# A change to a kernel

A Trainium2 kernel in raw Bass. Each change is traced through the code before it is run; then its result is given, and at the end why.

## The inputs

The reference program's inputs, by name, type and shape:

~~~text
x: float32 [32, 64, 512]
ctx_4096: float32 [32, 64, 512]
g_xattn: float32 [1]
g_ffn: float32 [1]
L0_xattn_Wq: float32 [4096, 512]
L0_xattn_Wk: float32 [1024, 512]
L0_xattn_Wv: float32 [1024, 512]
L0_xattn_Wd: float32 [512, 4096]
L0_ffn_qweight: int32 [512, 384]
L0_ffn_weight_scale: float32 [512, 1]
L0_ffn_weight_zero_point: float32 [512, 1]
L0_ffn_bias: float32 [512]
~~~

## The kernel

This version passes the check below. Parts that the changes do not touch are left out, as marked.

~~~python
from contextlib import ExitStack
import concourse.bass as bass
# ... lines 3 to 8 stand in the diff
AX = mybir.AxisListType
P = 128
B, S, D = 32, 64, 512
HEADS, GROUPS, DK = 32, 8, 128
HPG = HEADS // GROUPS
KC = D // P
TOKENS = B * S
BT = 512
BLOCKS = TOKENS // BT
TILES = BT // P
BPB = BT // S
PAIRS = HPG // 2
HI, LO = 0, 1
# ... lines 22 to 39 stand in the diff
        def sb(name, shape, dt=F32):
            return stack.enter_context(nc.sbuf_tensor(name, shape, dt))
        def bank(name):
            return stack.enter_context(nc.psum_tensor(name, [P, BT], F32))
        def sem(name):
            return stack.enter_context(nc.semaphore(name))
        xacc = sb("xacc", [P, BLOCKS * TILES, D])
        xT = sb("xT", [P, 2, KC, TOKENS], F16)
        cT = sb("cT", [P, 2, KC, TOKENS], F16)
        raw_q = sb("raw_q", [P, HPG, KC, DK])
        raw_k = sb("raw_k", [P, KC, DK])
        raw_v = sb("raw_v", [P, KC, DK])
        raw_d = sb("raw_d", [P, HPG, D])
        wq = sb("wq", [P, 2, HPG, KC, DK], F16)
        wk = sb("wk", [P, 2, KC, DK], F16)
        wv = sb("wv", [P, 2, KC, DK], F16)
# ... lines 56 to 65 left out
        c_raw = shared[:, :].rearrange("p (s n) -> p s n", s=2)
# ... lines 67 to 74 left out
        ident = sb("ident", [P, P], F16)
# ... lines 76 to 78 left out
        row_inv = sb("row_inv", [P, PAIRS, BPB])
# ... lines 80 to 110 stand in the diff
        av = [bank("av0"), bank("av1")]
        ps = bank("ps")
        pp = bank("pp")
        x0_ld = [sem(f"x0_ld{i}") for i in range(TILES)]
        x_ld = [sem(f"x_ld{i}") for i in range(BLOCKS)]
        c_ld = [sem(f"c_ld{i}") for i in range(BLOCKS)]
        g_ld = sem("g_ld")
        wq0_ld = [sem(f"wq0_ld{i}") for i in range(HPG)]
        wq_ld = sem("wq_ld")
        wkv_ld = sem("wkv_ld")
        wd_ld = sem("wd_ld")
# ... lines 122 to 124 left out
        const_0 = sem("const_0")
# ... lines 126 to 138 stand in the diff
        f_ok = sem("f_ok")
        wq_hi, wq_lo = sem("wq_hi"), sem("wq_lo")
# ... lines 141 to 155 stand in the diff
        k_mm, k_hi, k_lo = sem("k_mm"), sem("k_hi"), sem("k_lo")
# ... lines 157 to 174 left out
        def wait(eng, s, count):
            if not isinstance(count, int) or count > 0:
                eng.wait_ge(s, count)
# ... lines 178 to 185 left out
        def following(g, tb):
# ... lines 187 to 192 stand in the diff
            return (BLOCKS + tb - 1) * TILES if last and tb > 0 else None
        def ffn_bank(t):
            return (py if t < TILES else pa)[t % 2]
        def toks(tb):
            return slice(tb * BT, (tb + 1) * BT)
        block = stack.enter_context(nc.Block())
        @block.sync
        def _(sp):
            def load_x(tb):
# ... lines 202 to 209 stand in the diff
                             wqT[g].rearrange("p (h k n) -> p h k n", h=HPG, k=KC)).then_inc(wq_ld, 16)
            def load_kv(g):
                sp.dma_start(raw_k[:, :, :], wkT[g].rearrange("p (k n) -> p k n", k=KC)).then_inc(wkv_ld, 16)
                sp.dma_start(raw_v[:, :, :], wvT[g].rearrange("p (k n) -> p k n", k=KC)).then_inc(wkv_ld, 16)
            def load_d(g):
                sp.dma_start(raw_d[:, :, :], wdT[g].rearrange("p (h n) -> p h n", h=HPG)).then_inc(wd_ld, 16)
            def duplicate_v(m, par):
                sp.wait_ge(v_hi, m + 1)
                sp.wait_ge(v_lo, m + 1)
                for half in range(2):
                    for src in range(2):
                        sp.dma_start(v_dup[half * S:(half + 1) * S, par, src::2, :, :],
                                     v_nat[src * S:(src + 1) * S, :, :, :]).then_inc(v_dup_ld[par], 16)
            for t in range(TILES):
                sp.dma_start(xacc[:, t, :], x[t]).then_inc(x0_ld[t], 16)
# ... lines 225 to 237 stand in the diff
            duplicate_v(0, 0)
            load_ctx(3)
            def step(g, tb, first, last):
                _, tbm, m = following(g, tb)
                if not last and tb == 0:
# ... lines 243 to 246 left out
                    sp.wait_ge(wv_hi, g + 1)
                    sp.wait_ge(wv_lo, g + 1)
                    load_q(g + 1)
                    load_kv(g + 1)
                    sp.wait_ge(wd_hi, 4 * (g + 1))
# ... lines 252 to 259 stand in the diff
                    sp.dma_start(ff_rows[:, BIAS_ROW, :], bias.partition_broadcast(P)).then_inc(ff_ld, 16)
                if not (last and tb == BLOCKS - 1):
                    duplicate_v(m, tbm % 2)
# ... lines 263 to 269 left out
            groups(sp, step)
            for tb in range(BLOCKS):
                store(tb)
            sp.wait_ge(stored, 16 * BLOCKS * TILES)
        @block.gpsimd
# ... lines 275 to 281 stand in the diff
                pool.wait_ge(const_ok, half + 1)
# ... lines 283 to 300 stand in the diff
                pool.wait_ge(x_hi, t + 1)
                pool.tensor_tensor(xh[:, t % SLOTS, LO, :], xn[:, t % SLOTS, :], xh[:, t % SLOTS, HI, :],
# ... lines 303 to 309 stand in the diff
                    ins.then_inc(rs_ok, 1)
                    pool.wait_ge(rs_ok, count)
                for i in range(3):
                    y = rs[:, i, :]
                    chained(pool.tensor_tensor(rs_t[:, :], y, y, ALU.mult))
                    chained(pool.tensor_tensor(rs_t[:, :], rs_t[:, :], half_var[:, :], ALU.mult))
                    chained(pool.tensor_scalar(rs_t[:, :], rs_t[:, :], 1.5, 1.0 if i < 2 else XN_SCALE,
                                               ALU.add, ALU.mult))
                    chained(pool.tensor_tensor(rs[:, i + 1, :] if i < 2 else rstd[:, :], rs_t[:, :], y, ALU.mult))
            def residual(t):
# ... lines 320 to 322 left out
                pool.tensor_tensor(xacc[:, t, :], xacc[:, t, :], ff_rows[:, BIAS_ROW, :], ALU.add).then_inc(xb_ok, 1)
            def ffn_add(t):
                pool.wait_ge(xr_ok, t + 1)
# ... lines 326 to 358 stand in the diff
                        ffn_add(t)
                if ln is not None:
                    ln_rstd(ln // TILES)
                    if last and tb == BLOCKS - 1:
                        for t in range(TILES, 2 * TILES):
# ... lines 364 to 373 stand in the diff
                            ln_rstd(2 * BLOCKS - 1)
# ... lines 375 to 381 left out
        def _(act):
            def split_ctx(tb, chunks=range(KC)):
                if 0 in chunks:
                    act.wait_ge(c_ld[tb], 16)
                    act.wait_ge(c_mul_ok, tb + 1)
# ... lines 387 to 396 stand in the diff
                act.wait_ge(w_mul_ok, count)
                act.activation(wk[:, HI, :, :], raw_k[:, :, :], ACT.Copy, scale=w_mul[:, 1:2]).then_inc(wk_hi, 1)
            def split_wv(g):
                act.activation(wv[:, HI, :, :], raw_v[:, :, :], ACT.Copy, scale=w_mul[:, 2:3]).then_inc(wv_hi, 1)
# ... lines 401 to 404 left out
            def q_part(m, h):
                act.wait_ge(q_mm, 4 * m + h + 1)
                act.activation(q[:, HI, :, h, :], pa[h % 2][:, :].rearrange("p (b s) -> p b s", b=BPB), ACT.Copy,
                               scale=Q_SCALE).then_inc(q_hi, 1)
            def k_part(m):
                act.wait_ge(k_mm, m + 1)
                act.activation(k[:, HI, :], pa[0][:, :], ACT.Copy, scale=K_SCALE).then_inc(k_hi, 1)
            def v_part(m, par):
                act.wait_ge(v_mm, m + 1)
                wait(act, v_dup_ld[1 - par], 32 * (m + par))
                act.activation(v_nat[:, :, HI, :], pa[1][:, :].rearrange("p (t n) -> p t n", t=TILES), ACT.Copy,
                               scale=K_SCALE).then_inc(v_hi, 1)
# ... lines 417 to 437 left out
            def av_part(n, j):
                act.wait_ge(av_mm, 4 * n + j + 1)
                for bb in range(2):
                    at = (2 * j + bb) * S
                    last = act.activation(att[:, HI, :, at:at + S],
# ... lines 443 to 474 stand in the diff
            def step(g, tb, first, last):
                n = 4 * g + tb
                gm, tbm, m = following(g, tb)
                ahead = not (last and tb == BLOCKS - 1)
                reweigh = tb == 2 and not last
                ln = ln_tiles(tb, first, last)
# ... lines 481 to 503 left out
                if ahead:
                    k_part(m)
                p_transposed(n, 1)
                av_part(n, 0)
# ... lines 508 to 518 stand in the diff
                    ln_out(ln)
                    ln_hi(ln + SLOTS, last)
# ... lines 521 to 530 left out
            ln_hi(t0 + SLOTS, True)
            for t in range(1, TILES):
# ... lines 533 to 590 stand in the diff
                dve.tensor_scalar(f_y[:, cols], c_pow[:, cols], w_now[:, 1:2], tgy[:, 0:1],
                                  ALU.mult, ALU.mult).then_inc(f_ok, 1)
                dve.wait_ge(f_ok, count)
            def lo_part(out, in0, scale, hi, done):
                dve.scalar_tensor_tensor(out=out, in0=in0, scalar=scale, in1=hi,
                                         op0=ALU.mult, op1=ALU.subtract).then_inc(done, 1)
            def split_wq(g, h):
                dve.wait_ge(wq_hi, 4 * g + h + 1)
                lo_part(wq[:, LO, h, :, :], raw_q[:, h, :, :], w_mul[:, 0:1], wq[:, HI, h, :, :], wq_lo)
            def split_wk(g):
                dve.wait_ge(wk_hi, g + 1)
                lo_part(wk[:, LO, :, :], raw_k[:, :, :], w_mul[:, 1:2], wk[:, HI, :, :], wk_lo)
            def split_wv(g):
                dve.wait_ge(wv_hi, g + 1)
                lo_part(wv[:, LO, :, :], raw_v[:, :, :], w_mul[:, 2:3], wv[:, HI, :, :], wv_lo)
# ... lines 606 to 609 left out
            def q_part(m, h):
                dve.wait_ge(q_hi, 4 * m + h + 1)
                lo_part(q[:, LO, :, h, :], pa[h % 2][:, :].rearrange("p (b s) -> p b s", b=BPB), Q_SCALE,
                        q[:, HI, :, h, :], q_lo)
            def k_part(m):
                dve.wait_ge(k_hi, m + 1)
                lo_part(k[:, LO, :], pa[0][:, :], K_SCALE, k[:, HI, :], k_lo)
            def v_part(m):
                dve.wait_ge(v_hi, m + 1)
                lo_part(v_nat[:, :, LO, :], pa[1][:, :].rearrange("p (t n) -> p t n", t=TILES), K_SCALE,
                        v_nat[:, :, HI, :], v_lo)
# ... lines 621 to 644 left out
            def av_part(n, j):
                dve.wait_ge(av_hi, 4 * n + j + 1)
                for bb in range(2):
                    at = (2 * j + bb) * S
                    last = dve.scalar_tensor_tensor(
# ... lines 650 to 666 left out
            def ln_stats(tb, second):
                call = tb + (BLOCKS if second else 0)
# ... lines 669 to 672 left out
                dve.tensor_scalar(var_e[:, :], mv[:, :, 1], LN_EPS, None, ALU.add).then_inc(seed_ok, 1)
                dve.tensor_scalar(half_var[:, :], mv[:, :, 1], LN_EPS, -0.5, ALU.add, ALU.mult).then_inc(seed_ok, 1)
                dve.wait_ge(seed_ok, 4 * call + 2)
                dve.tensor_scalar(rs_bits[:, :], var_e[:, :].bitcast(I32), 1, None,
                                  ALU.logical_shift_right).then_inc(seed_ok, 1)
# ... lines 678 to 695 stand in the diff
                word, shift = ((0, 0), (0, 6), (1, 0), (2, 0))[j]
                dve.tensor_scalar(xn[:, j % 2, :].bitcast(I32), ff_raw[:, word, :], shift, 63,
                                  ALU.logical_shift_right, ALU.bitwise_and).then_inc(ffw_int, 1)
# ... lines 699 to 709 left out
            def ffn_zero(t):
                dve.wait_ge(xb_ok, t + 1)
                dve.wait_ge(x_hi, BLOCKS * TILES + t + 1)
                dve.scalar_tensor_tensor(out=xacc[:, t, :], in0=ff_rows[:, ZERO_ROW, :], scalar=x_sum[:, t:t + 1],
                                         in1=xacc[:, t, :], op0=ALU.mult, op1=ALU.add).then_inc(xr_ok, 1)
            def ffn_scaled(t):
                wait(dve, out_pool, t - len(xs) + 1)
# ... lines 717 to 725 stand in the diff
                dve.tensor_tensor(xacc[:, t, :], xacc[:, t, :], xs[t % len(xs)], ALU.add).then_inc(out_dve, 1)
# ... lines 727 to 771 stand in the diff
            def step(g, tb, first, last):
                n = 4 * g + tb
                gm, tbm, m = following(g, tb)
                ahead = not (last and tb == BLOCKS - 1)
                reweigh = tb == 2 and not last
                ln = ln_tiles(tb, first, last)
                final = last and tb == BLOCKS - 1
# ... lines 779 to 784 stand in the diff
                scores(n, tb, 0)
                if first and tb in (1, 2):
                    ctx_scale(tb + 1)
                if first and tb < 2:
# ... lines 789 to 792 left out
                    ffn_scaled(1)
# ... lines 794 to 799 stand in the diff
                if ahead:
                    q_part(m, 1)
# ... lines 802 to 804 left out
                    ffn_scaled(3)
# ... lines 806 to 820 stand in the diff
                    ffn_scaled(4)
# ... lines 822 to 837 left out
                for j in range(TILES):
# ... lines 839 to 843 left out
                    if ln is not None and j == 0:
                        for t in range(SLOTS):
# ... lines 846 to 859 stand in the diff
                            split_wq(g + 1, 2 * j + 1)
                        elif j == 2:
                            split_wk(g + 1)
                            split_wv(g + 1)
# ... lines 864 to 892 left out
        def _(pe):
# ... lines 894 to 902 left out
            def q_unit(gm, tbm, m, h, in_first):
                pe.wait_ge(wq_hi, 4 * gm + h + 1)
                pe.wait_ge(wq_lo, 4 * gm + h + 1)
                if h == 0:
                    if in_first:
                        pe.wait_ge(xT_ok, TILES * (tbm + 1))
                    wait(pe, k_hi, m)
                    wait(pe, k_lo, m)
                elif h == 1:
                    wait(pe, v_hi, m)
                    wait(pe, v_lo, m)
                else:
                    pe.wait_ge(q_hi, 4 * m + h - 1)
                    pe.wait_ge(q_lo, 4 * m + h - 1)
                product(pa[h % 2][:, :], lambda a, i: wq[:, a, h, i, :], lambda b, i: xT[:, b, i, toks(tbm)],
                        KC).then_inc(q_mm, 1)
            def k_unit(gm, tbm, m, in_first):
                pe.wait_ge(wk_hi, gm + 1)
                pe.wait_ge(wk_lo, gm + 1)
                pe.wait_ge(q_hi, 4 * m + 3)
                pe.wait_ge(q_lo, 4 * m + 3)
# ... lines 924 to 930 stand in the diff
                if 0 in tiles:
                    pe.wait_ge(wv_hi, gm + 1)
# ... lines 933 to 941 left out
            def score_unit(n, p):
# ... lines 943 to 948 left out
                for b in range(BPB):
                    for a, c in PASSES:
                        last = pe.matmul(ps[:, b * S:(b + 1) * S],
                                         q[:, a, b, 2 * p:2 * p + 2, :].rearrange("p e s -> p (e s)"),
# ... lines 953 to 962 stand in the diff
                                        pr[:, p, b, :, :].rearrange("p c s -> p (c s)"), ident[:, :])
                last.then_inc(pT_mm, 1)
# ... lines 965 to 977 left out
            def y_unit(g, n, j):
# ... lines 979 to 983 left out
                wait(pe, y_ok, 4 * n + j - 1)
                product(py[j % 2][:, :], lambda a, h: att[:, a, h, j * P:(j + 1) * P],
# ... lines 986 to 992 stand in the diff
                bank16 = av[t % 2][:, :].bitcast(F16)
                for c in (HI, LO):
                    for i in range(KC):
                        if t < BLOCKS * TILES:
                            part = xh[:, t % SLOTS, c, i * P:(i + 1) * P]
                        else:
                            part = xh[:, t % SLOTS, c, :].rearrange("p (i j) -> p j i", j=KC)[:, i, :]
# ... lines 1000 to 1002 left out
            def ffn_unit(t, n):
# ... lines 1004 to 1013 left out
                if t not in (TILES, TILES + 1):
                    wait(pe, f_scaled, t - 1)
                for i in range(KC):
                    for a in (HI, LO):
# ... lines 1018 to 1034 stand in the diff
                ahead = not (last and tb == BLOCKS - 1)
# ... lines 1036 to 1041 stand in the diff
                    ffn_unit(1, n)
# ... lines 1043 to 1048 stand in the diff
                if final:
# ... lines 1050 to 1052 left out
                if ahead:
# ... lines 1054 to 1060 stand in the diff
                    k_unit(gm, tbm, m, in_first)
                p_transpose(n, 1)
# ... lines 1063 to 1129 left out
~~~

## The check

Each version is built for the chip and then run in the instruction-level simulator with its race detector on. The run must end, and the outputs must be finite and agree with the reference within bounds. A version can fail by a data race, a semaphore race, a deadlock, NaN or inf, wrong values, a read of memory that it has not written, or a refusal by the build. The simulator fills memory that was never written with NaN and refuses most reads of bytes that still belong to an earlier tile.

## Change 1, to the kernel above

~~~diff
--- before.py
+++ after.py
@@ -3,6 +3,7 @@
 from concourse import mybir
 F32 = mybir.dt.float32
 F16 = mybir.dt.float16
+BF16 = mybir.dt.bfloat16
 I32 = mybir.dt.int32
 ALU = mybir.AluOpType
 ACT = mybir.ActivationFunctionType
@@ -22,18 +23,21 @@
 PASSES = ((HI, HI), (HI, LO), (LO, HI))
 SLOTS = 3
 FFN_POOL_TILES = BLOCKS * TILES - 3
-WARM_UP = 16
+DVE_LO = (2, 3, 28, 29, 30, 31)
+C0_DVE = (2, 3)
+WARM_UP = (4, 8)
 LN_EPS = 1e-5
 XN_SCALE = 2.0 ** 8
-W_SCALE = 2.0 ** 12
-Q_SCALE = 2.0 ** -15
-K_SCALE = 2.0 ** -20
+W_BOUND = 2.0 ** 15
+Q_SCALE = 2.0 ** -12
+K_SCALE = 2.0 ** -15
 P_SCALE = 2.0 ** 10
 AV_SCALE = 2.0 ** -10
-SCORE_UNSCALE = 1.0 / (XN_SCALE * W_SCALE * Q_SCALE * W_SCALE * W_SCALE * K_SCALE) * DK ** -0.5
-Y_UNSCALE = 1.0 / (W_SCALE * W_SCALE * K_SCALE * W_SCALE)
+SCORE_UNSCALE = 1.0 / (XN_SCALE * W_BOUND * Q_SCALE * W_BOUND * W_BOUND * K_SCALE) * DK ** -0.5
+Y_UNSCALE = 1.0 / (W_BOUND * W_BOUND * K_SCALE * W_BOUND)
 MASKED = -3.0e38
-EXPONENT = 0x7F800000
+BOUND_BITS = float(65 << 23)
+FACTOR_BITS = float(204 << 23)
 RSQRT_MAGIC = 0x5F3759DF
 def build(nc, x, ctxT, wqT, wkT, wvT, wdT, g_x, g_f, qw, w_scale, w_zero, bias, out):
     with ExitStack() as stack:
@@ -80,31 +84,30 @@
         gates = sb("gates", [P, 2])
         tg = sb("tg", [P, 2])
         tgy = sb("tgy", [P, 1])
-        head_max = sb("head_max", [P, HPG])
-        w_max = sb("w_max", [P, 4])
-        w_all = sb("w_all", [P, 4])
-        w_grd = sb("w_grd", [P, 4])
-        w_pow = sb("w_pow", [P, 4])
-        w_inv = sb("w_inv", [P, 4])
-        w_mul = sb("w_mul", [P, 4])
+        ones = sb("ones", [P, 1])
+        junk = sb("junk", [P, 2 * D], BF16)
+        w_ss = sb("w_ss", [P, 6])
+        w_exp = sb("w_exp", [P, 4], I32)
+        w_two = sb("w_two", [P, 2, 4])
+        w_pow, w_mul = w_two[:, 0, :], w_two[:, 1, :]
         w_prod = sb("w_prod", [P, 2])
         w_now = sb("w_now", [P, 2])
         f_score = sb("f_score", [P, BLOCKS])
         f_y = sb("f_y", [P, BLOCKS])
-        c_max = sb("c_max", [P, BLOCKS])
-        c_all = sb("c_all", [P, BLOCKS])
-        c_grd = sb("c_grd", [P, BLOCKS])
-        c_pow = sb("c_pow", [P, BLOCKS])
-        c_inv = sb("c_inv", [P, BLOCKS])
-        c_mul = sb("c_mul", [P, BLOCKS])
+        c_ss = sb("c_ss", [P, 2 * BLOCKS])
+        c_exp = sb("c_exp", [P, BLOCKS], I32)
+        c_two = sb("c_two", [P, 2, BLOCKS])
+        c_pow, c_mul = c_two[:, 0, :], c_two[:, 1, :]
         bn = sb("bn", [P, TILES, 6])
         mv = sb("mv", [P, TILES, 2])
-        var_e = sb("var_e", [P, TILES])
-        half_var = sb("half_var", [P, TILES])
+        ln_small = sb("ln_small", [P, 5, TILES])
+        var_e = ln_small[:, 0, :]
+        half_var = ln_small[:, 1, :]
         rs_bits = sb("rs_bits", [P, TILES], I32)
         rs = sb("rs", [P, 3, TILES])
-        rs_t = sb("rs_t", [P, TILES])
-        rstd = sb("rstd", [P, TILES])
+        rs_t = ln_small[:, 2, :]
+        rs_u = ln_small[:, 3, :]
+        rstd = ln_small[:, 4, :]
         x_sum = sb("x_sum", [P, BLOCKS * TILES])
         pa = [bank("pa0"), bank("pa1")]
         py = [bank("py0"), bank("py1")]
@@ -126,13 +129,10 @@
         const_ok = sem("const_ok")
         tanh_ok = sem("tanh_ok")
         tgy_ok = sem("tgy_ok")
-        head_max_ok = sem("head_max_ok")
-        w_max_ok = sem("w_max_ok")
-        w_max_seen = sem("w_max_seen")
-        w_red_ok = sem("w_red_ok")
-        w_grd_ok = sem("w_grd_ok")
+        w_ss_ok = sem("w_ss_ok")
+        w_nm = sem("w_nm")
+        w_exp_ok = sem("w_exp_ok")
         w_pow_ok = sem("w_pow_ok")
-        w_inv_ok = sem("w_inv_ok")
         w_mul_ok = sem("w_mul_ok")
         w_prod_ok = sem("w_prod_ok")
         w_now_ok = sem("w_now_ok")
@@ -141,15 +141,15 @@
         wk_hi, wk_lo = sem("wk_hi"), sem("wk_lo")
         wv_hi, wv_lo = sem("wv_hi"), sem("wv_lo")
         wd_hi, wd_lo = sem("wd_hi"), sem("wd_lo")
-        c_max_ok, c_red_ok, c_grd_ok, c_pow_ok, c_inv_ok, c_mul_ok = [
-            sem(s) for s in ("c_max_ok", "c_red_ok", "c_grd_ok", "c_pow_ok", "c_inv_ok", "c_mul_ok")]
-        c_hi, c_scaled, c_lo = sem("c_hi"), sem("c_scaled"), sem("c_lo")
+        c_ss_ok, c_nm, c_exp_ok, c_pow_ok, c_mul_ok = [
+            sem(s) for s in ("c_ss_ok", "c_nm", "c_exp_ok", "c_pow_ok", "c_mul_ok")]
+        c_hi, c_scaled, c_lo, c0_lo = sem("c_hi"), sem("c_scaled"), sem("c_lo"), sem("c0_lo")
         bn_ok = sem("bn_ok")
         mv_ok = sem("mv_ok")
         seed_ok = sem("seed_ok")
-        rs_ok = sem("rs_ok")
+        rs_ok, rs0_ok = sem("rs_ok"), sem("rs0_ok")
         xn_ok = sem("xn_ok")
-        x_hi, x_lo = sem("x_hi"), sem("x_lo")
+        x_hi, x_lo, xd_lo = sem("x_hi"), sem("x_lo"), sem("xd_lo")
         xT_mm = sem("xT_mm")
         xT_ok = sem("xT_ok")
         q_mm, q_hi, q_lo = sem("q_mm"), sem("q_hi"), sem("q_lo")
@@ -187,6 +187,15 @@
             return (g, tb + 1, 4 * g + tb + 1) if tb + 1 < BLOCKS else (g + 1, 0, 4 * g + BLOCKS)
         def scales(g):
             return g + 3
+        def squares(g):
+            return 6 * (g + 1)
+        def wait_x_lo(eng, t):
+            if t in DVE_LO:
+                eng.wait_ge(xd_lo, DVE_LO.index(t) + 1)
+            elif t >= 0:
+                eng.wait_ge(x_lo, t + 1 - sum(u < t for u in DVE_LO))
+        def c_pool(tb, kc):
+            return KC * tb + kc + 1 - (len(C0_DVE) if tb > 0 else 0)
         def ln_tiles(tb, first, last):
             if first and tb < 2:
                 return (tb + 2) * TILES
@@ -202,8 +211,10 @@
                 sp.dma_start(xacc[:, tb * TILES:(tb + 1) * TILES, :],
                              x[tb * TILES:(tb + 1) * TILES].rearrange("t p d -> p t d")).then_inc(x_ld[tb], 16)
             def load_ctx(tb):
-                wait(sp, c_scaled, KC * (tb - 1))
-                wait(sp, c_lo, KC * (tb - 1))
+                if tb > 1:
+                    sp.wait_ge(c_hi, KC * (tb - 1))
+                    sp.wait_ge(c_lo, c_pool(tb - 2, KC - 1 - (len(C0_DVE) if tb == 2 else 0)))
+                    sp.wait_ge(c0_lo, len(C0_DVE))
                 sp.dma_start(c_raw[:, tb % 2, :], ctxT[tb]).then_inc(c_ld[tb], 16)
             def load_q(g):
                 sp.dma_start(raw_q[:, :, :, :],
@@ -225,13 +236,13 @@
             for h in range(HPG):
                 sp.dma_start(raw_q[:, h, :, :],
                              wqT[0][:, h * D:(h + 1) * D].rearrange("p (k n) -> p k n", k=KC)).then_inc(wq0_ld[h], 16)
-            load_x(1)
             load_ctx(0)
             load_kv(0)
+            load_x(1)
+            load_ctx(1)
             load_d(0)
             sp.dma_start(gates[:, 0:1], g_x.partition_broadcast(P)).then_inc(g_ld, 16)
             sp.dma_start(gates[:, 1:2], g_f.partition_broadcast(P)).then_inc(g_ld, 16)
-            load_ctx(1)
             load_x(2)
             load_x(3)
             load_ctx(2)
@@ -252,8 +263,8 @@
                     sp.wait_ge(wd_lo, 4 * (g + 1))
                     load_d(g + 1)
                 if last and tb == 0:
-                    sp.wait_ge(c_scaled, KC * BLOCKS)
-                    sp.wait_ge(c_lo, KC * BLOCKS)
+                    sp.wait_ge(c_hi, KC * BLOCKS)
+                    sp.wait_ge(c_lo, c_pool(BLOCKS - 1, KC - 1))
                     sp.dma_start(ff_raw, qw.rearrange("c p n -> p c n")).then_inc(ff_ld, 16)
                     sp.dma_start(ff_rows[:, ZERO_ROW, :], w_zero.partition_broadcast(P)).then_inc(ff_ld, 16)
                     sp.dma_start(ff_rows[:, SCALE_ROW, :], w_scale.partition_broadcast(P)).then_inc(ff_ld, 16)
@@ -275,7 +286,8 @@
         def _(pool):
             pool.memset(ident[:, :], 0.0).then_inc(const_0, 1)
             pool.memset(mask[:, :, :], 0.0).then_inc(const_0, 1)
-            pool.wait_ge(const_0, 2)
+            pool.memset(ones[:, :], 1.0).then_inc(const_0, 1)
+            pool.wait_ge(const_0, 3)
             pool.affine_select(out=ident[:, :], in_=ident[:, :], compare_op=ALU.not_equal, fill=1.0, base=0,
                                pattern=[[-1, P]], channel_multiplier=1).then_inc(const_ok, 1)
             for half in range(2):
@@ -283,18 +295,9 @@
                 rows = mask[half * S:(half + 1) * S, 0, :]
                 pool.affine_select(out=rows, in_=rows, compare_op=ALU.is_ge, fill=MASKED, base=0,
                                    pattern=[[-1, S]], channel_multiplier=1).then_inc(const_ok, 1)
-            def reduce_ctx(tb):
-                pool.wait_ge(c_max_ok, tb + 1)
-                pool.partition_all_reduce(c_all[:, tb:tb + 1], c_max[:, tb:tb + 1], P,
-                                          bass.bass_isa.ReduceOp.max).then_inc(c_red_ok, 1)
-            def reduce_w(maxima, cols):
-                pool.wait_ge(w_max_ok, maxima)
-                pool.sem_inc(w_max_seen, 1)
-                pool.partition_all_reduce(w_all[:, cols], w_max[:, cols], P,
-                                          bass.bass_isa.ReduceOp.max).then_inc(w_red_ok, 1)
             def ctx_lo(tb, chunks=range(KC)):
                 for kc in chunks:
-                    pool.wait_ge(c_scaled, KC * tb + kc + 1)
+                    pool.wait_ge(c_scaled, c_pool(tb, kc))
                     pool.tensor_tensor(cT[:, LO, kc, toks(tb)], c_raw[:, tb % 2, kc * BT:(kc + 1) * BT],
                                        cT[:, HI, kc, toks(tb)], ALU.subtract).then_inc(c_lo, 1)
             def ln_lo(t):
@@ -303,7 +306,7 @@
                                    ALU.subtract).then_inc(x_lo, 1)
             def ln_rstd(call):
                 pool.wait_ge(seed_ok, 4 * (call + 1))
-                count = 12 * call
+                count = 12 * (call - 1)
                 def chained(ins):
                     nonlocal count
                     count += 1
@@ -326,33 +329,16 @@
                 pool.wait_ge(f_scaled, t + 1)
                 pool.tensor_tensor(xacc[:, t, :], xacc[:, t, :], xs[t % len(xs)], ALU.add).then_inc(out_pool, 1)
             pool.wait_ge(const_ok, 3)
-            ln_rstd(0)
-            reduce_w(1, slice(0, 1))
-            pool.wait_ge(w_red_ok, 1)
             for t in range(2):
                 ln_lo(t)
-            pool.wait_ge(x_lo, TILES)
-            reduce_ctx(0)
-            pool.wait_ge(c_red_ok, 1)
-            reduce_w(3, slice(1, 3))
-            pool.wait_ge(w_red_ok, 2)
-            ctx_lo(0)
+            ctx_lo(0, range(KC - len(C0_DVE)))
             ln_rstd(1)
-            pool.wait_ge(c_lo, KC)
-            reduce_ctx(1)
-            pool.wait_ge(c_red_ok, 2)
             for t in range(TILES):
                 ln_lo(TILES + t)
-            pool.wait_ge(x_lo, 2 * TILES)
-            reduce_w(4, slice(3, 4))
-            pool.wait_ge(w_red_ok, 3)
             ctx_lo(1)
             def step(g, tb, first, last):
                 ln = ln_tiles(tb, first, last)
                 if first and tb in (1, 2):
-                    pool.wait_ge(x_lo, (tb + 2) * TILES)
-                    reduce_ctx(tb + 1)
-                    pool.wait_ge(c_red_ok, tb + 2)
                     ctx_lo(tb + 1)
                 if last and tb == BLOCKS - 1:
                     for t in range(TILES):
@@ -364,10 +350,6 @@
                             ffn_add(t)
                     for t in range(TILES):
                         ln_lo(ln + t)
-                if not last and tb == 1:
-                    if first:
-                        pool.wait_ge(x_lo, BLOCKS * TILES)
-                    reduce_w(4 * (g + 2), slice(0, 4))
                 if last and tb > 0:
                     for t in range((tb - 1) * TILES, tb * TILES):
                         if t == (BLOCKS - 1) * TILES - 2:
@@ -387,10 +369,41 @@
                 for kc in chunks:
                     part = c_raw[:, tb % 2, kc * BT:(kc + 1) * BT]
                     act.activation(cT[:, HI, kc, toks(tb)], part, ACT.Copy, scale=c_mul[:, tb:tb + 1]).then_inc(c_hi, 1)
+                    if tb == 0 and kc in C0_DVE:
+                        continue
                     act.activation(part, part, ACT.Copy, scale=c_mul[:, tb:tb + 1]).then_inc(c_scaled, 1)
+            def ctx_squares(tb, w_before):
+                act.wait_ge(c_ld[tb], 16)
+                for half in range(2):
+                    if half == 0:
+                        act.wait_ge(w_ss_ok, w_before)
+                    else:
+                        act.wait_ge(c_ss_ok, 2 * tb + 1)
+                    act.activation(junk[:, :], c_raw[:, tb % 2, half * 2 * D:(half + 1) * 2 * D], ACT.Square,
+                                   accum_out=c_ss[:, 2 * tb + half:2 * tb + half + 1]).then_inc(c_ss_ok, 1)
+            def squares_q(g, half):
+                if half == 0 and (not isinstance(g, int) or g > 0):
+                    act.wait_ge(wq_ld, 16 * g)
+                wait(act, w_ss_ok, 6 * g + half)
+                act.activation(junk[:, :], raw_q[:, 2 * half:2 * half + 2, :, :].rearrange("p h k n -> p (h k n)"),
+                               ACT.Square, accum_out=w_ss[:, half:half + 1]).then_inc(w_ss_ok, 1)
+            def squares_kv(g, c_before=0):
+                act.wait_ge(wkv_ld, 32 * (g + 1))
+                wait(act, c_ss_ok, c_before)
+                for i, raw in enumerate((raw_k, raw_v)):
+                    act.wait_ge(w_ss_ok, 6 * g + 2 + i)
+                    act.activation(junk[:, 0:D], raw[:, :, :].rearrange("p k n -> p (k n)"),
+                                   ACT.Square, accum_out=w_ss[:, 2 + i:3 + i]).then_inc(w_ss_ok, 1)
+            def squares_d(g, c_before=0):
+                act.wait_ge(wd_ld, 16 * (g + 1))
+                wait(act, c_ss_ok, c_before)
+                for half in range(2):
+                    act.wait_ge(w_ss_ok, 6 * g + 4 + half)
+                    act.activation(junk[:, :], raw_d[:, 2 * half:2 * half + 2, :].rearrange("p h n -> p (h n)"),
+                                   ACT.Square, accum_out=w_ss[:, 4 + half:5 + half]).then_inc(w_ss_ok, 1)
             def split_wq(g, h):
                 if h == 0:
-                    act.wait_ge(w_mul_ok, scales(g) if not isinstance(g, int) or g > 0 else 1)
+                    act.wait_ge(w_mul_ok, scales(g))
                 act.activation(wq[:, HI, h, :, :], raw_q[:, h, :, :], ACT.Copy,
                                scale=w_mul[:, 0:1]).then_inc(wq_hi, 1)
             def split_wk(g, count):
@@ -443,32 +456,35 @@
                                           av[j % 2][:, bb * 256:(bb + 1) * 256].rearrange("p (h s) -> p h s", h=HPG),
                                           ACT.Copy, scale=AV_SCALE)
                 last.then_inc(av_hi, 1)
+            for half in range(2):
+                for h in (2 * half, 2 * half + 1):
+                    act.wait_ge(wq0_ld[h], 16)
+                squares_q(0, half)
             for t in range(SLOTS):
                 ln_hi(t, False)
             ln_out(0)
             ln_hi(SLOTS, False)
             for t in range(1, TILES):
                 ln_out(t)
-            act.wait_ge(wq_hi, 2)
-            for h in range(2, HPG):
-                split_wq(0, h)
+            ctx_squares(0, 2)
             q_part(0, 0)
+            squares_kv(0, 2)
+            q_part(0, 1)
             split_ctx(0, (0, 1))
-            q_part(0, 1)
-            split_wk(0, 2)
-            split_wv(0)
             q_part(0, 2)
             split_ctx(0, (2, 3))
             q_part(0, 3)
-            k_part(0)
             for t in range(SLOTS):
                 ln_hi(TILES + t, False)
-            v_part(0, 0)
+            k_part(0)
+            ctx_squares(1, 4)
             ln_out(TILES)
             ln_hi(TILES + SLOTS, False)
+            v_part(0, 0)
             ln_out(TILES + 1)
             ln_out(TILES + 2)
             ln_out(TILES + 3)
+            squares_d(0, 4)
             act.wait_ge(g_ld, 32)
             act.activation(tg[:, :], gates[:, :], ACT.Tanh).then_inc(tanh_ok, 1)
             split_ctx(1)
@@ -508,11 +524,20 @@
                 av_part(n, 1)
                 if ahead:
                     v_part(m, tbm % 2)
+                if tb == 1 and not last:
+                    squares_q(g + 1, 0)
                 av_part(n, 2)
                 if reweigh:
                     for h in range(HPG):
                         split_wq(g + 1, h)
+                if tb == 1 and not last:
+                    squares_q(g + 1, 1)
                 av_part(n, 3)
+                if first and tb < 2:
+                    ctx_squares(tb + 2, 6 + 2 * tb)
+                if tb == 1 and not last:
+                    squares_kv(g + 1, 2 * BLOCKS if first else 0)
+                    squares_d(g + 1)
                 if ln is not None:
                     for t in range(SLOTS):
                         ln_hi(ln + t, last)
@@ -533,58 +558,37 @@
                 ln_out(t0 + t)
         @block.vector
         def _(dve):
-            def power_of_two(raw, guarded, pow2, inverse, factor, cols, red_ok, grd_ok, pow_ok, inv_ok_, mul_ok, count):
-                dve.wait_ge(red_ok, count)
-                dve.tensor_scalar(guarded[:, cols], raw[:, cols], 1e-30, None, ALU.max).then_inc(grd_ok, 1)
-                dve.wait_ge(grd_ok, count)
-                dve.tensor_scalar(pow2[:, cols].bitcast(I32), guarded[:, cols].bitcast(I32), EXPONENT, None,
-                                  ALU.bitwise_and).then_inc(pow_ok, 1)
-                dve.wait_ge(pow_ok, count)
-                dve.reciprocal(inverse[:, cols], pow2[:, cols]).then_inc(inv_ok_, 1)
-                dve.wait_ge(inv_ok_, count)
-                dve.tensor_scalar(factor[:, cols], inverse[:, cols], W_SCALE, None, ALU.mult).then_inc(mul_ok, 1)
-            def ctx_max(tb):
-                dve.wait_ge(c_ld[tb], 16)
-                dve.tensor_reduce(c_max[:, tb:tb + 1], c_raw[:, tb % 2, :], AX.X, ALU.max,
-                                  apply_absolute_value=True).then_inc(c_max_ok, 1)
+            def powers_of_two(norms, exps, pow2, factor, cols, nm, exp_done, pow_done, mul_done, count):
+                dve.wait_ge(nm, count)
+                dve.tensor_scalar(exps[:, cols], norms.bitcast(I32), 24, 23, ALU.logical_shift_right,
+                                  ALU.logical_shift_left).then_inc(exp_done, 1)
+                dve.wait_ge(exp_done, count)
+                dve.tensor_scalar(factor[:, cols].bitcast(I32), exps[:, cols], -1.0, FACTOR_BITS,
+                                  ALU.mult, ALU.add).then_inc(mul_done, 1)
+                dve.tensor_scalar(pow2[:, cols].bitcast(I32), exps[:, cols], BOUND_BITS, None,
+                                  ALU.add).then_inc(pow_done, 1)
             def ctx_scale(tb):
-                power_of_two(c_all, c_grd, c_pow, c_inv, c_mul, slice(tb, tb + 1),
-                             c_red_ok, c_grd_ok, c_pow_ok, c_inv_ok, c_mul_ok, tb + 1)
-            def weight_max(g, which):
-                if 0 in which:
-                    dve.wait_ge(wq_ld, 16 * g)
-                if 1 in which:
-                    dve.wait_ge(wkv_ld, 32 * (g + 1))
-                for i, raw in enumerate((raw_q[:, :, :, :].rearrange("p h k n -> p (h k n)"),
-                                         raw_k[:, :, :].rearrange("p k n -> p (k n)"),
-                                         raw_v[:, :, :].rearrange("p k n -> p (k n)"),
-                                         raw_d[:, :, :].rearrange("p h n -> p (h n)"))):
-                    if i not in which:
-                        continue
-                    if i == 3:
-                        dve.wait_ge(wd_ld, 16 * (g + 1))
-                    dve.tensor_reduce(w_max[:, i:i + 1], raw, AX.X, ALU.max,
-                                      apply_absolute_value=True).then_inc(w_max_ok, 1)
-            def first_wq_max():
-                for h in range(HPG):
-                    dve.wait_ge(wq0_ld[h], 16)
-                    dve.tensor_reduce(head_max[:, h:h + 1], raw_q[:, h, :, :].rearrange("p k n -> p (k n)"), AX.X,
-                                      ALU.max, apply_absolute_value=True).then_inc(head_max_ok, 1)
-                dve.wait_ge(head_max_ok, HPG)
-                dve.tensor_reduce(w_max[:, 0:1], head_max[:, :], AX.X, ALU.max).then_inc(w_max_ok, 1)
-            def weight_scale(g, cols, count):
-                power_of_two(w_all, w_grd, w_pow, w_inv, w_mul, cols,
-                             w_red_ok, w_grd_ok, w_pow_ok, w_inv_ok, w_mul_ok, count)
+                powers_of_two(pp[:, 4:5], c_exp, c_pow, c_mul, slice(tb, tb + 1),
+                              c_nm, c_exp_ok, c_pow_ok, c_mul_ok, tb + 1)
+            def weight_scale(cols, count):
+                powers_of_two(pp[:, cols], w_exp, w_pow, w_mul, cols,
+                              w_nm, w_exp_ok, w_pow_ok, w_mul_ok, count)
+            def ctx_lo(tb, chunks):
+                for kc in chunks:
+                    dve.wait_ge(c_hi, KC * tb + kc + 1)
+                    lo_part(cT[:, LO, kc, toks(tb)], c_raw[:, tb % 2, kc * BT:(kc + 1) * BT], c_mul[:, tb:tb + 1],
+                            cT[:, HI, kc, toks(tb)], c0_lo)
             def weight_products(g, count):
+                dve.wait_ge(w_pow_ok, count)
                 for i in range(2):
                     dve.tensor_tensor(w_prod[:, i:i + 1], w_pow[:, 2 * i:2 * i + 1], w_pow[:, 2 * i + 1:2 * i + 2],
                                       ALU.mult).then_inc(w_prod_ok, 1)
-                dve.wait_ge(w_mul_ok, count)
             def unscale(g, cols, count):
                 if cols.start == 0:
                     dve.wait_ge(w_prod_ok, 2 * (g + 1))
                     dve.tensor_copy(w_now[:, :], w_prod[:, :]).then_inc(w_now_ok, 1)
                     dve.wait_ge(w_now_ok, g + 1)
+                dve.wait_ge(c_pow_ok, cols.stop)
                 dve.tensor_scalar(f_score[:, cols], c_pow[:, cols], w_now[:, 0:1], SCORE_UNSCALE,
                                   ALU.mult, ALU.mult).then_inc(f_ok, 1)
                 wait(dve, y_ok, 16 * g)
@@ -678,18 +682,35 @@
                 dve.wait_ge(seed_ok, 4 * call + 3)
                 dve.tensor_scalar(rs[:, 0, :].bitcast(I32), rs_bits[:, :], -1.0, float(RSQRT_MAGIC),
                                   ALU.mult, ALU.add).then_inc(seed_ok, 1)
+            def first_rstd():
+                dve.wait_ge(seed_ok, 4)
+                count = 0
+                def chained(ins):
+                    nonlocal count
+                    count += 1
+                    ins.then_inc(rs0_ok, 1)
+                    dve.wait_ge(rs0_ok, count)
+                for i in range(3):
+                    y = rs[:, i, :]
+                    chained(dve.tensor_tensor(rs_t[:, :], y, half_var[:, :], ALU.mult))
+                    chained(dve.tensor_tensor(rs_u[:, :], rs_t[:, :], y, ALU.mult))
+                    if i < 2:
+                        chained(dve.scalar_tensor_tensor(out=rs[:, i + 1, :], in0=rs_u[:, :], scalar=1.5, in1=y,
+                                                         op0=ALU.add, op1=ALU.mult))
+                chained(dve.tensor_scalar(rs_u[:, :], rs_u[:, :], 1.5, XN_SCALE, ALU.add, ALU.mult))
+                chained(dve.tensor_tensor(rstd[:, :], rs_u[:, :], rs[:, 2, :], ALU.mult))
             def ln_norm(t):
-                dve.wait_ge(rs_ok, 12 * (t // TILES + 1))
-                wait(dve, x_lo, t - SLOTS + 1)
+                if t >= TILES:
+                    dve.wait_ge(rs_ok, 12 * (t // TILES))
+                wait_x_lo(dve, t - SLOTS)
                 at = t % TILES
                 dve.tensor_scalar(xn[:, t % SLOTS, :], xacc[:, t % (BLOCKS * TILES), :], mv[:, at, 0:1],
                                   rstd[:, at:at + 1], ALU.subtract, ALU.mult).then_inc(xn_ok, 1)
             def ln_lo(t):
                 dve.wait_ge(x_hi, t + 1)
-                dve.wait_ge(x_lo, t)
                 dve.wait_ge(xn_ok, t + 1)
                 dve.tensor_tensor(xh[:, t % SLOTS, LO, :], xn[:, t % SLOTS, :], xh[:, t % SLOTS, HI, :],
-                                  ALU.subtract).then_inc(x_lo, 1)
+                                  ALU.subtract).then_inc(xd_lo, 1)
             def ffn_weight(j):
                 if j == 0:
                     dve.wait_ge(ff_ld, 64)
@@ -717,9 +738,8 @@
                 dve.wait_ge(f_mm, t + 1)
                 dve.tensor_tensor(xs[t % len(xs)], ffn_bank(t)[:, :], ff_rows[:, SCALE_ROW, :],
                                   ALU.mult).then_inc(f_scaled, 1)
-            def wq_high(h):
-                dve.tensor_scalar(wq[:, HI, h, :, :], raw_q[:, h, :, :], w_mul[:, 0:1], None,
-                                  ALU.mult).then_inc(wq_hi, 1)
+            def high(out, raw, col, done):
+                dve.tensor_scalar(out, raw, w_mul[:, col:col + 1], None, ALU.mult).then_inc(done, 1)
             def ffn_result(t):
                 dve.wait_ge(xr_ok, t + 1)
                 dve.wait_ge(f_scaled, t + 1)
@@ -727,45 +747,42 @@
             for t in range(TILES):
                 ln_bn(0, t, False)
             ln_stats(0, False)
-            first_wq_max()
+            first_rstd()
             for t in range(SLOTS):
                 ln_norm(t)
-            weight_scale(0, slice(0, 1), 1)
+            weight_scale(slice(0, 1), 1)
             dve.wait_ge(w_mul_ok, 1)
-            wq_high(0)
+            high(wq[:, HI, 0, :, :], raw_q[:, 0, :, :], 0, wq_hi)
+            ln_lo(2)
             ln_norm(SLOTS)
-            wq_high(1)
-            ln_lo(2)
+            split_wq(0, 0)
             ln_lo(3)
-            split_wq(0, 0)
-            split_wq(0, 1)
-            ctx_max(0)
-            split_wq(0, 2)
-            ctx_scale(0)
-            weight_max(0, (1, 2))
-            q_part(0, 0)
-            split_wq(0, 3)
-            weight_scale(0, slice(1, 3), 2)
-            q_part(0, 1)
+            for h in range(1, HPG):
+                high(wq[:, HI, h, :, :], raw_q[:, h, :, :], 0, wq_hi)
+                split_wq(0, h)
             for t in range(2):
                 ln_bn(1, t, False)
+            ctx_scale(0)
+            q_part(0, 0)
+            weight_scale(slice(1, 3), 2)
+            dve.wait_ge(w_mul_ok, 2)
+            high(wk[:, HI, :, :], raw_k[:, :, :], 1, wk_hi)
             split_wk(0)
-            q_part(0, 2)
+            q_part(0, 1)
             for t in range(2, TILES):
                 ln_bn(1, t, False)
             ln_stats(1, False)
+            high(wv[:, HI, :, :], raw_v[:, :, :], 2, wv_hi)
             split_wv(0)
-            q_part(0, 3)
-            ctx_max(1)
-            k_part(0)
+            q_part(0, 2)
+            ctx_lo(0, C0_DVE)
             for t in range(SLOTS):
                 ln_norm(TILES + t)
+            q_part(0, 3)
+            k_part(0)
+            ln_norm(TILES + SLOTS)
             ctx_scale(1)
             v_part(0)
-            ln_norm(TILES + SLOTS)
-            weight_max(0, (3,))
-            weight_scale(0, slice(3, 4), 3)
-            weight_products(0, 3)
             dve.wait_ge(tanh_ok, 1)
             dve.tensor_scalar(tgy[:, :], tg[:, 0:1], Y_UNSCALE, None, ALU.mult).then_inc(tgy_ok, 1)
             dve.wait_ge(tgy_ok, 1)
@@ -779,6 +796,8 @@
                 if first:
                     if tb == 0:
                         dve.wait_ge(const_ok, 3)
+                        weight_scale(slice(3, 4), 3)
+                        weight_products(0, 3)
                     unscale(g, slice(tb, tb + 1), 2 * (tb + 1))
                 elif tb == 0:
                     unscale(g, slice(0, BLOCKS), 2 * BLOCKS + 2 * g)
@@ -794,6 +813,9 @@
                 if ahead:
                     q_part(m, 0)
                 scores(n, tb, 1)
+                if reweigh:
+                    weight_scale(slice(0, 4), scales(g + 1))
+                    weight_products(g + 1, scales(g + 1))
                 normalise(n, 0)
                 if final:
                     ffn_scaled(2)
@@ -806,15 +828,10 @@
                 if ahead:
                     q_part(m, 2)
                 p_part(n, 1)
-                if reweigh:
-                    weight_scale(g + 1, slice(0, 4), scales(g + 1))
-                    weight_products(g + 1, scales(g + 1))
                 if ahead:
                     q_part(m, 3)
                 if tb == 0:
                     split_wd(g)
-                if first and tb == 1:
-                    ctx_max(3)
                 if ahead:
                     k_part(m)
                 if final:
@@ -846,14 +863,10 @@
                             ln_norm(ln + t)
                     if ln is not None and j == 1:
                         ln_norm(ln + SLOTS)
-                    if first and tb == 0 and j == 2:
-                        ctx_max(2)
                     if last and tb == 0:
                         ffn_weight(j)
                     if last and tb == 2:
                         ffn_zero(j)
-                    if tb == 1 and not last:
-                        weight_max(g + 1, ((0,), (1, 2), (3,), ())[j])
                     if reweigh:
                         if j < 2:
                             split_wq(g + 1, 2 * j)
@@ -924,7 +937,10 @@
                 def chunk(i):
                     if in_first:
                         pe.wait_ge(c_hi, KC * tbm + i + 1)
-                        pe.wait_ge(c_lo, KC * tbm + i + 1)
+                        if tbm == 0 and i in C0_DVE:
+                            pe.wait_ge(c0_lo, C0_DVE.index(i) + 1)
+                        else:
+                            pe.wait_ge(c_lo, c_pool(tbm, i))
                 product(pa[0][:, :], lambda a, i: wk[:, a, i, :], lambda b, i: cT[:, b, i, toks(tbm)],
                         KC, chunk).then_inc(k_mm, 1)
             def v_unit(gm, tbm, m, tiles):
@@ -953,10 +969,12 @@
                                          k[:, c, b * S:(b + 1) * S],
                                          start=((a, c) == PASSES[0]), stop=((a, c) == PASSES[-1]))
                 last.then_inc(s_mm, 1)
-            def p_transpose(n, p):
+            def p_transpose(n, p, norms=None):
                 pe.wait_ge(p_hi, 2 * n + p + 1)
                 pe.wait_ge(p_lo, 2 * n + p + 1)
                 wait(pe, pT_ok, 2 * n + p)
+                if norms:
+                    pe.wait_ge(*norms)
                 bank16 = pp[:, :].bitcast(F16)
                 for b in range(BPB):
                     last = pe.transpose(bank16[:, b * P:(b + 1) * P],
@@ -986,7 +1004,7 @@
                         lambda b, h: wd[:, b, h, :], HPG).then_inc(y_mm, 1)
             def ln_transpose(t, av_before):
                 pe.wait_ge(x_hi, t + 1)
-                pe.wait_ge(x_lo, t + 1)
+                wait_x_lo(pe, t)
                 wait(pe, xT_ok, t - 1)
                 wait(pe, av_hi, av_before)
                 wait(pe, av_lo, av_before)
@@ -1018,17 +1036,39 @@
                         last = pe.matmul(ffn_bank(t)[:, :], xT[:, a, i, t * P:(t + 1) * P], ff_w[:, i, :],
                                          start=(i == 0 and a == HI), stop=(i == KC - 1 and a == LO))
                 last.then_inc(f_mm, 1)
+            def norm_sum(col, parts):
+                for i, part in enumerate(parts):
+                    last = pe.matmul(pp[:, col:col + 1], ones[:, :].to_broadcast([P, P]), part, start=(i == 0), stop=(i == len(parts) - 1))
+                return last
+            def ctx_norm(tb):
+                pe.wait_ge(c_ss_ok, 2 * tb + 2)
+                norm_sum(4, [c_ss[:, 2 * tb + i:2 * tb + i + 1] for i in range(2)]).then_inc(c_nm, 1)
+            def weight_norms(cols, ready):
+                pe.wait_ge(w_ss_ok, ready)
+                for col in cols:
+                    last = norm_sum(col, [w_ss[:, i:i + 1] for i in ((0, 1), (2,), (3,), (4, 5))[col]])
+                last.then_inc(w_nm, 1)
+            def warm_up(count):
+                for _ in range(count):
+                    pe.matmul(pp[:, :], ident[:, :], ident[:, :].unsqueeze(1).to_broadcast([P, BT // P, P]),
+                              start=True, stop=True)
             pe.wait_ge(const_ok, 1)
             pe.wait_ge(seed_ok, 4)
-            for _ in range(WARM_UP):
-                pe.matmul(pp[:, :], ident[:, :], ident[:, :].unsqueeze(1).to_broadcast([P, BT // P, P]),
-                          start=True, stop=True)
+            warm_up(WARM_UP[0])
+            weight_norms((0,), 2)
+            pe.wait_ge(w_exp_ok, 1)
+            warm_up(WARM_UP[1])
             for t in range(TILES):
                 ln_transpose(t, 0)
-            for h in range(HPG):
+            q_unit(0, 0, 0, 0, True)
+            ctx_norm(0)
+            q_unit(0, 0, 0, 1, True)
+            weight_norms((1, 2), 4)
+            for h in range(2, HPG):
                 q_unit(0, 0, 0, h, True)
             k_unit(0, 0, 0, True)
             v_unit(0, 0, 0, range(TILES))
+            ctx_norm(1)
             def step(g, tb, first, last):
                 n = 4 * g + tb
                 gm, tbm, m = following(g, tb)
@@ -1036,6 +1076,8 @@
                 in_first = first and tbm > 0
                 ln = ln_tiles(tb, first, last)
                 final = last and tb == BLOCKS - 1
+                if first and tb == 0:
+                    weight_norms((3,), squares(0))
                 score_unit(n, 0)
                 if final:
                     ffn_unit(0, n)
@@ -1043,6 +1085,10 @@
                 if first and tb == 0:
                     for t in range(TILES, 2 * TILES):
                         ln_transpose(t, 0)
+                if first and tb in (1, 2):
+                    ctx_norm(tb + 1)
+                if tb == 2 and not last:
+                    weight_norms(range(4), squares(g + 1))
                 if ahead:
                     q_unit(gm, tbm, m, 0, in_first)
                 score_unit(n, 1)
@@ -1054,7 +1100,12 @@
                     q_unit(gm, tbm, m, 1, in_first)
                     q_unit(gm, tbm, m, 2, in_first)
                     q_unit(gm, tbm, m, 3, in_first)
-                p_transpose(n, 0)
+                if first and tb == 0:
+                    p_transpose(n, 0, (w_exp_ok, 3))
+                elif tb == 2 and not last:
+                    p_transpose(n, 0, (w_exp_ok, scales(g + 1)))
+                else:
+                    p_transpose(n, 0)
                 if final:
                     ffn_unit(5, n)
                 if ahead:
~~~

### Trace

1. Hunks in order.
 - Constants: `DVE_LO`, `C0_DVE`, `WARM_UP=(4,8)`, `W_BOUND=2**15`, new Q/K scales, `BOUND_BITS`, `FACTOR_BITS`.
 - Buffers: maxima go; `ones`, `junk` (BF16), `w_ss`, `w_exp`, `w_two`, `c_ss`, `c_exp`, `c_two`, `ln_small` come.
 - Semaphores: `w_ss_ok`, `w_nm`, `w_exp_ok`, `c_ss_ok`, `c_nm`, `c_exp_ok`, `c0_lo`, `rs0_ok`, `xd_lo`.
 - Helpers: `squares`, `wait_x_lo`, `c_pool`.
 - SP: `load_ctx` waits on `c_hi`, `c_lo`, `c0_lo`; prologue loads reordered.
 - Pool: all-reduces and `ln_rstd(0)` removed, `ones` set, `ctx_lo(0)` only for chunks 0 and 1.
 - ACT: squares with `accum_out`; prologue and step order changed.
 - DVE: `powers_of_two` reads `pp`; `first_rstd`, `high`, `ctx_lo`; new order.
 - PE: `norm_sum` into `pp` columns 0 to 4; norms in prologue and steps 0, 1, 2; `p_transpose` takes an extra wait.

2. Scale arithmetic. `norms.bitcast(I32), 24, 23` shifted right then left gives (E>>1)<<23 for the sum of squares with biased exponent E. Adding 65<<23 gives 2^((E>>1)-62); 204<<23 minus it gives 2^(77-(E>>1)). The product is 2^15 = `W_BOUND`. With E=127+e, the power is 2^(1+floor((e+1)/2)), above the square root of the sum, so scaled values stay under 2^15 and fit F16. All bit patterns are multiples of 2^23, exact in the fp32 ALU. `SCORE_UNSCALE` and `Y_UNSCALE` use the same constant. Values hold.

3. Context counts. `c_scaled` for block 0 counts only chunks 0, 1, to 2. `c_pool(0,1)` is 2; `c_pool(1,0)` is 4+0+1-2 = 3; `c_pool(1,3)` is 6; `c_pool(3,3)` is 14. `load_ctx(2)` waits `c_hi` 4, `c_lo` `c_pool(0,1)`=2 and `c0_lo` 2, so every reader of slot 0 is finished. `load_ctx(3)` waits 8, 6, 2. All match.

4. LN low parts. `DVE_LO` holds 2, 3, 28 to 31. `wait_x_lo` for t=0, 1 gives `x_lo` 1, 2; for t=4 it gives 5-2 = 3, Pool's third `ln_lo`. `ln_rstd(1)` starts at 0 and ends at 12, what `ln_norm(4)` waits for; tiles 0 to 3 use `first_rstd`, chained on `rs0_ok`.

5. Does `junk` get rewritten without order? `squares_q(0,1)` waits `w_ss_ok` 1, `ctx_squares(0,2)` waits 2, `squares_kv(0,2)` waits `c_ss_ok` 2, `ctx_squares(1,4)` waits `w_ss_ok` 4, `squares_d(0,4)` waits `c_ss_ok` 4 and then `w_ss_ok` 4 and 5. In group 0 step 1, `ctx_squares(3, 8)` follows two `squares_q(1, ...)` that take the count from 6 to 8, and kv and d bring it to 12 = `squares(1)`. The counts close.

6. PSUM bank `pp`. `warm_up(WARM_UP[1])` sits behind `w_exp_ok` 1, so DVE has finished reading column 0. `p_transpose(n, 0)` at step 1 has no `c_exp_ok` wait, but DVE's `ctx_scale(2)` waits on its own `exp_done` before the later p parts, and PE waits `p_lo`. That order holds.
 `ctx_norm(0)` followed by `weight_norms((1, 2), 4)` is weaker: PE waits only `w_ss_ok` 4 (ACT) before writing columns 1 and 2, while DVE's `ctx_scale(0)` may be reading column 4 of the same bank. Between them stands `q_unit(0,0,0,1)`, which needs DVE's `split_wq(0,1)` only. The Trainium skill's PSUM page says a TensorE write and a VectorE read of one bank and quadrant collide whatever the columns. The same shape recurs at step 2 with `ctx_norm(3)` then `weight_norms(range(4))`. This is a possible conflict that depends on timing.

7. Does the PE queue progress through the prologue? Through `weight_norms((0,), 2)`: ACT runs both `squares_q(0, half)` first, after `wq0_ld`. `w_exp_ok` 1 follows from DVE's `weight_scale(slice(0, 1), 1)`. The first four transposes need `x_hi`, `x_lo`, `xd_lo`; DVE's `ln_lo(3)` needs `ln_hi(3)`, which stands after `ln_out(0)`, and transpose 0 is free to run. `ctx_norm(0)` needs `c_ss_ok` 2, from `ctx_squares(0, 2)` right after `ln_out(3)`. `weight_norms((1, 2), 4)` needs `squares_kv(0, 2)`, which is after ACT `q_part(0, 0)`; that needs `q_mm` 1, already issued. Then `k_unit`, `v_unit`, and `ctx_norm(1)` with `c_ss_ok` 4 from `ctx_squares(1, 4)`, after ACT `k_part(0)`. PE reaches step 0.

8. Step 0 on PE opens with
 `if first and tb == 0: weight_norms((3,), squares(0))`
 whose first line is `pe.wait_ge(w_ss_ok, ready)`, ready = 6*(0+1) = 6. Who raises `w_ss_ok` from 4 to 6? Only `squares_d(0, 4)`. On ACT the order is `ctx_squares(1, 4)`, `ln_out(TILES)`, `ln_hi(TILES + SLOTS)`, `v_part(0, 0)`, `ln_out(TILES + 1)` to `ln_out(TILES + 3)`, and only then `squares_d(0, 4)`. So ACT must pass `ln_out(4)` to `ln_out(7)` first.

9. What does `ln_out(4)` need? Its body is left out. The printed lines leave one reading: PE's `ln_transpose` puts the tile in `av[t % 2]` and waits `xT_ok` t-1 before reusing a bank; `ln_out` is the ACT step after each `ln_hi`, and `ln_hi(SLOTS)` follows `ln_out(0)` because slot 0 is freed by transpose 0. No other printed routine takes the transposed tile to `xT`. So `ln_out(t)` waits for transpose t.
 Transposes 4 to 7 are issued by PE at
 `if first and tb == 0: for t in range(TILES, 2 * TILES): ln_transpose(t, 0)`,
 after `score_unit(n, 0)` in step 0, hence after `weight_norms((3,), 6)`. The PE prologue, printed whole, transposes only `range(TILES)`.

10. The cycle: PE stands at `w_ss_ok` >= 6 with the value 4; ACT stands at `ln_out(4)`, awaiting a transpose queued behind that PE wait. Could PE pass over its own wait? The Trainium skill's TensorE page lets only LDWEIGHTS be pulled ahead; matmuls stay in program order. Could `squares_d` go ahead on ACT? That queue is strict FIFO. Neither count has another source.
 The rest follow: DVE stops in `v_part(0)` on `v_hi`, as ACT `v_part` is behind `ln_out(4)`; Pool stops in `ln_lo(7)` on `x_hi` 8; SP stops in `duplicate_v(0, 0)`. In the old order score unit 0 needed nothing from ACT beyond `ln_out(4)`; the new wait is what closes the ring.

11. Weighing. Arithmetic, counts and the other waits close. The `pp` bank overlap of step 6 lies earlier in time but depends on the schedule. The PE/ACT cycle is met on every schedule, before the first score is computed. The forecast is that the run stops with PE and ACT waiting on each other.

Verdict before the run: it deadlocks (chance of passing: 4 in 100).

### Result

The version failed with a data race.

~~~text
PsumBankConflict: PSUM bank conflict (core 0): PE WRITE(pp) and the earlier DVE READ(pp) both use PSUM bank 7, partitions 0-31, and nothing orders them: the earlier instruction is DVE instruction #42 and engine PE is only synchronized with DVE instructions through #35.
Prior Instruction I-1542 : DVE TensorScalarPtr wait:S[c_nm]>=1 out=[dt.int32@c_exp_set:[[4, 128], [1, 1]]] in=[dt.int32@pp_set+4:[[512, 128], [1, 1]], 24, 23] op0=AluOpType.logical_shift_right reverse0=False op1=AluOpType.logical_shift_left reverse1=False apply_transpose=False is_tensor_scalar_addr=False is_scalar_tensor_tensor=False is_tensor_tensor_scan=False negate_second_output=False  update:S[c_exp_ok]++1
Current Instruction I-2988 :  PE Matmult wait:S[w_ss_ok]>=4 out=[dt.float32@pp_set+1:[[512, 128], [1, 1]]] in=[dt.float32@w_ss_set+2:[[6, 128], [1, 1]], dt.float32@ones_set:[[1, 128], [0, 128]]] start_tensor_calc=True stop_tensor_calc=True tile_size=(128, 128) tile_position=(0, 0) 
~~~

## Trying a fix

Step 6 found it: PE's `w_ss_ok` 4 leaves the column 1 write to `pp`, bank 7, unordered after DVE #42, `ctx_scale(0)`; PE knows #35. `c_exp_ok` must order it, likewise at steps 0 and 2. Step 10's cycle needs column 3's sum after the transposes.

~~~diff
--- before.py
+++ after.py
@@ -1064,4 +1064,5 @@
             ctx_norm(0)
             q_unit(0, 0, 0, 1, True)
+            pe.wait_ge(c_exp_ok, 1)
             weight_norms((1, 2), 4)
             for h in range(2, HPG):
@@ -1077,6 +1078,4 @@
                 ln = ln_tiles(tb, first, last)
                 final = last and tb == BLOCKS - 1
-                if first and tb == 0:
-                    weight_norms((3,), squares(0))
                 score_unit(n, 0)
                 if final:
@@ -1086,7 +1085,12 @@
                     for t in range(TILES, 2 * TILES):
                         ln_transpose(t, 0)
+                if first and tb == 0:
+                    pe.wait_ge(c_exp_ok, 2)
+                    weight_norms((3,), squares(0))
                 if first and tb in (1, 2):
                     ctx_norm(tb + 1)
                 if tb == 2 and not last:
+                    if first:
+                        pe.wait_ge(c_exp_ok, BLOCKS)
                     weight_norms(range(4), squares(g + 1))
                 if ahead:
~~~

The waits for `c_exp_ok` 1, 2 and 4 follow the `ctx_norm` calls that let DVE raise them, so they order the bank without a ring. Transposes 4 to 7 now precede the wait for `w_ss_ok` 6, so ACT can reach `squares_d(0, 4)`. DVE's `weight_scale(slice(3, 4), 3)` waits longer, but those transposes need only its prologue. Left-out waits and same-engine orders could still hide a fault; passing is likely. Chance of passing: 80 in 100.

The patched version passed the check.

The run confirms that the race is gone and that the patched version ends with right values; it was not run on a chip. The `c_exp_ok` waits cure the fault, since they order PE's writes after the reads. No run tested the waits for 2 and `BLOCKS`, or the move, alone. The move rests on `ln_out`, whose body is left out. It gives up summing column 3 ahead of score unit 0.

## Why change 1 failed

The PSUM page's rule decides: a TensorE write and a VectorE read of one bank and quadrant need an order, whatever the columns. Before the change the maxima were reduced by Pool into SBUF, and no printed DVE line read `pp`. The change put the sums into `pp` and left this write without a wait for `ctx_scale(0)`'s read, though `w_exp_ok` 1 guards the read of column 0. `pe.wait_ge(c_exp_ok, 1)` waits for the increment that the read itself carries.

A chip would be exposed too: the PSUM page says the hardware neither arbitrates nor stalls, raises `PSUM_COLLISION`, and colliding reads mostly return wrong data. Whether the two overlap in a given run depends on timing (not run).

The trace in hindsight. Step 6 found the exact pair. Step 11 then ranked it below the deadlock because it "depends on the schedule". That was unexamined: the check includes a race detector, and its message asks whether anything orders the pair, not whether they met in time. Step 6 had shown that PE's wait reaches only `split_wq(0,1)`, and step 7 that PE runs past this write before step 0, so the race came first on the trace's own facts.

Step 6 also stopped short: `weight_norms((3,), squares(0))` against `ctx_scale(1)` is equally unordered in the printed lines. The furthest DVE work that PE's printed waits name before it is `ctx_lo(0, C0_DVE)`, through `c0_lo` 2 in `k_unit`, and `ctx_scale(1)` comes later on DVE. The patched version waits for `c_exp_ok` 2 there, and for `BLOCKS` at the step 2 pair.

The ring of steps 8 to 10 was never seen in a run, as the race stopped the check. It rests on `ln_out`, whose body is left out. The patched version does not have it: PE now issues transposes 4 to 7 before it waits for `squares_d(0, 4)`.

To carry over. When small results of different columns share one PSUM bank, check that each TensorE write is ordered, directly or through other waits, against every VectorE or ScalarE access to the same bank and quadrant; a pair found unordered there is reported by a race detector when it is reached, ahead of a hang later in the same program.
